# A change to a kernel

A Trainium2 kernel in raw Bass. Each change is traced through the code before it is run; then its result is given, and at the end why.

## The inputs

From the reference program:

~~~python
kernel_name = 'mk_vit_tower_cls_d1_tok_img1024_r4_28602a'
~~~

The reference program's inputs, by name, type and shape:

~~~text
x: float32 [8, 512, 256, 4]
cls_tok: float32 [1, 1, 256]
L0_tok_weight: float32 [256, 4]
L0_tok_weighted_sum: float32 [256, 256]
L0_attn_WQ: float32 [256, 256]
L0_attn_WK: float32 [256, 256]
L0_attn_WV: float32 [256, 256]
L0_attn_WO: float32 [256, 256]
L0_ffn_router_w: float32 [256, 8]
L0_ffn_router_b: float32 [8]
L0_ffn_w1: float32 [8, 256, 64]
L0_ffn_w2: float32 [8, 64, 1024]
L0_ffn_lin2_w: float32 [1024, 256]
L0_ffn_lin2_b: float32 [256]
~~~

## The kernel

This version passes the check below. Parts that the changes do not touch are left out, as marked.

~~~python
from contextlib import ExitStack
import concourse.bass as bass
from concourse import mybir
ALU = mybir.AluOpType
ACT = mybir.ActivationFunctionType
AX_X = mybir.AxisListType.X
F32 = mybir.dt.float32
BF16 = mybir.dt.bfloat16
P = 128
B, S, IN, DD = 8, 512, 256, 4
D, NH, DK = 256, 16, 16
NE, RK, F = 8, 64, 1024
NT = S // P
KX = IN * DD // P
HT = D // P
NC = NE * RK // P
NF = F // P
CHUNKS = 4 * NT
EPS = 1e-5
MASKED = -1e30
Q_PART = (0, 0, 1, 1, 0, 2)
K_PART = (0, 1, 0, 1, 2, 0)
STACK = DK * len(Q_PART)
MAX_UNITS = [(qt, h, n) for qt, n in ((0, 4), (1, 2), (2, 1), (3, 1)) for h in range(0, NH, n)]
EXP_UNITS = [[(j, 1) for j in range(4)], [(j, 1) for j in range(4)], [(0, 2), (2, 2)], [(0, 4)]]
N_EXP = 4 * sum(len(u) for u in EXP_UNITS)
S_CLS, S_MAX, S_MT, S_EXP = 0, 1, 1 + len(MAX_UNITS), 2 + len(MAX_UNITS)
S_USES = S_EXP + N_EXP
MAX_FROM = 1
SLOTS = 3
CONSTS = 20
def tok_uses(t):
    return [("xt", t, 0), ("xt", t, 1), ("tok", t)]
UP_USES = [("zt1", 0), ("zt1", 1), ("qk", 0)]
def tail_uses(new, tiles):
    def filler(*uses):
        return list(uses) if new else []
    out = filler(("qk", 1)) + ([("bt", 3)] if tiles == NT else [])
    out += filler(("qk", 2)) + [("att", 0), ("att", 1)] + filler(("qk", 3))
    out += [("wo", t) for t in range(0, tiles, 2)]
    out += filler(("v", 0)) + [("zt2", 0), ("zt2", 1)] + filler(("v", 2)) + [("lt",)]
    if tiles < NT:
        return out + [("w1", 0), ("rt",), ("tt", 0)]
    return out + [("w1", 0), ("rt",), ("w1", 1), ("w1", 2), ("tt", 0), ("w1", 3), ("tt", 1), ("tt", 2), ("tt", 3)]
def attention_uses(new):
    out = tok_uses(0) + tok_uses(1)[0:2] if new else []
    for q in range(4):
        if new and q + 1 < NT:
            out.append(("tok", q + 1))
        if q:
            out.append(("bt", q - 1))
        if new and q + 2 < NT:
            out += tok_uses(q + 2)[0:2]
    return out + (UP_USES if new else [])
W2_USES = [("w2", f) for f in range(NF)]
PRO_ORDER = (
    [("ws", 0), ("ws", 1), ("wt",), ("wrep",)] + [("wtok", k) for k in range(KX)]
# ... lines 58 to 60 left out
BODY_ORDER = W2_USES + attention_uses(True) + tail_uses(True, NT)
LAST_ORDER = W2_USES + attention_uses(False) + tail_uses(False, NT)
BODY_USES = len(BODY_ORDER)
assert BODY_USES % SLOTS == 0 and S_USES % SLOTS == 0
OFFSET = {"pro": {u: n for n, u in enumerate(PRO_ORDER)},
# ... lines 66 to 68 left out
def wait(eng, sem, value):
    if isinstance(value, int) and value <= 0:
        return
    eng.wait_ge(sem, value)
def first(b):
    return isinstance(b, int) and b == 0
def brought_up(nb):
    return ("pro", 0) if first(nb) else ("body", nb - 1)
def tail_of(b):
    if isinstance(b, int):
        return ("pro", 0) if b == 0 else ("body", b - 1) if b < B else ("last", B - 1)
    return ("body", b - 1)
def units_of(c):
    n = S_EXP + sum(len(EXP_UNITS[k % NT]) for k in range(c))
    return [(n + i, j, w) for i, (j, w) in enumerate(EXP_UNITS[c % NT])]
class Steps:
    def __init__(self, eng, sem):
        self.eng, self.sem, self.base, self.n = eng, sem, 0, 0
# ... lines 87 to 90 left out
    def loop(self, turn, per):
        self.start = self.n
        self.base, self.n = self.start + turn * per, 0
    def end(self, turns, per):
        assert self.n == per, (self.n, per)
        self.base, self.n = 0, self.start + turns * per
def build(nc, x, cls_tok, weight, wsum, WQ, WK, WV, WO, rw, rb, w1, w2, lw, lb, out):
    ctx = ExitStack()
    with ctx:
        def sb(name, shape, dt=F32):
            return ctx.enter_context(nc.sbuf_tensor(name, shape, dt))
        def sem(name):
            return ctx.enter_context(nc.semaphore(name))
        bank = [ctx.enter_context(nc.psum_tensor(f"bank{i}", [P, 512], F32)) for i in range(8)]
        scratch = nc.dram_tensor("qk_parts", (3, 4 * P, S), BF16, kind="Internal").ap()
# ... lines 106 to 118 left out
        wv = sb("wv", [P, HT, D])
# ... lines 120 to 122 left out
        w1_sb = sb("w1_sb", [P, HT, NE * RK])
        w2_sb = sb("w2_sb", [P, NC, F])
        lw_sb = sb("lw_sb", [P, NF, D])
        bias = sb("bias", [P, D])
# ... lines 127 to 133 left out
        x1 = sb("x1", [P, NT, D])
        x1b = sb("x1b", [P, NT, D])
        z = sb("z", [P, NT, D])
        zT = sb("zT", [P, HT, S])
        aT = sb("aT", [P, HT, S])
        stats = sb("stats", [P, NT, 6])
        mv = sb("mv", [P, 3, NT])
        veps = sb("veps", [P, NT])
        rstd = sb("rstd", [P, NT])
        qT = sb("qT", [P, HT, S])
        parts = sb("parts", [P, 3, 4, S], BF16)
        qs = sb("qs", [P, NH, S], BF16)
        ks = sb("ks", [P, NH, S], BF16)
        va = sb("va", [P, NT, NH, 2 * DK])
        cs = sb("cs", [P, NT, NH])
# ... lines 149 to 151 left out
        mT = sb("mT", [P, S], BF16)
# ... lines 153 to 186 left out
        hc_ready = sem("hc_ready")
        var_ready, rstd_ready = sem("var_ready"), sem("rstd_ready")
        z_ready = sem("z_ready")
        first_ready, second_ready, third_ready = sem("first_ready"), sem("second_ready"), sem("third_ready")
        scr_w, scr_r = sem("scr_w"), sem("scr_r")
        mhl_ready, cs_ready, pcls_ready, ocls_ready = (
            sem(n) for n in ("mhl_ready", "cs_ready", "pcls_ready", "ocls_ready"))
        qs_max = sem("qs_max")
# ... lines 195 to 200 left out
        lin_full, out_ready, out_stored = sem("lin_full"), sem("out_ready"), sem("out_stored")
        def d_at(part, name, b):
            n = OFFSET[part][name]
            i, k = n % SLOTS, n // SLOTS
            return bank[5 + i], d_full[i], d_free[i], k if part == "pro" else b * (BODY_USES // SLOTS) + k
        def s_at(n, b):
            i, k = n % SLOTS, n // SLOTS
            return bank[i], s_full[i], s_free[i], b * (S_USES // SLOTS) + k
        def written(eng, part, name, b):
            ps, full, free, k = d_at(part, name, b)
            eng.wait_ge(full, k + 1)
            return ps, free
        def taken(eng, part, name, b):
            ps, full, free, k = d_at(part, name, b)
            eng.wait_ge(free, k + 1)
        def scored(eng, n, b):
            ps, full, free, k = s_at(n, b)
            eng.wait_ge(full, k + 1)
            return ps, free
        def score_taken(eng, n, b):
            ps, full, free, k = s_at(n, b)
            eng.wait_ge(free, k + 1)
        block = ctx.enter_context(nc.Block())
        @block.sync
        def _(sp):
            def load_x(b, t):
# ... lines 227 to 231 left out
            def stack(b):
                wait(sp, scr_r, 2 * len(Q_PART) * 16 * b)
                for p, ready in enumerate((first_ready, second_ready, third_ready)):
                    sp.wait_ge(ready, 4 * b + 4)
# ... lines 236 to 245 left out
            def store(b):
                sp.wait_ge(out_ready, 4 * b + 5)
                sp.dma_start(out[b, 1:, :].rearrange("(t p) d -> p t d", p=P), x1b[:, :, :]).then_inc(out_stored, 16)
# ... lines 249 to 268 left out
            def turn(b, new=True):
                if new:
                    load_x(b + 1, 0)
                    load_x(b + 1, 1)
                if first(b):
                    sp.wait_ge(out_ready, 1)
                    sp.dma_start(out[:, 0, :], x1b[0:B, 0, :]).then_inc(out_stored, 16)
                else:
                    store(b - 1)
                if new:
                    load_x(b + 1, 2)
                    load_x(b + 1, 3)
                    stack(b + 1)
# ... lines 282 to 288 left out
        def _(pool):
            G = nc.gpsimd
# ... lines 291 to 325 left out
            def rsqrt(n, tiles):
                pool.wait_ge(var_ready, n + 1)
                G.tensor_tensor(rstd[:, 0:tiles], veps[:, 0:tiles], minus_half[:, 0:tiles], ALU.pow).then_inc(rstd_ready, 1)
# ... lines 329 to 357 left out
            def turn(part, b, new=True):
                cls_values(b)
                if new:
                    rsqrt(2 * b + 3, NT)
                    third_parts(b + 1, (0, 1))
                rsqrt(2 * b + 4 if new else 2 * b + 3, NT)
                if new:
                    third_parts(b + 1, (2, 3))
                add_bias(part, b, b + 1, NT)
# ... lines 367 to 371 left out
        def _(act):
            A = nc.scalar
            def copy(part, name, b, dst, src):
                ps, free = written(act, part, name, b)
                A.activation(dst, src(ps), ACT.Copy).then_inc(free, 1)
# ... lines 377 to 383 left out
            def second_part(part, b, i):
                taken(act, part, ("qk", i), b)
                A.activation(parts[:, 1, i, :], rest[:, i % 2, :], ACT.Copy).then_inc(second_ready, 1)
            def v_tiles(part, b, t):
                copy(part, ("v", t), b, va[:, t:t + 2, :, 0:DK], lambda ps: ps[:, :].rearrange("p (t h d) -> p t h d", t=2, d=DK))
            def tT_tile(part, b, t):
                copy(part, ("tt", t), b, tT[:, :, t * P:(t + 1) * P], lambda ps: ps[:, :].rearrange("p (c n) -> p c n", c=NC))
            def tail(part, b, nb, new, tiles):
                if new:
                    first_part(part, b, nb, 0)
                    first_part(part, b, nb, 1)
                    second_part(part, b, 0)
                    first_part(part, b, nb, 2)
                    second_part(part, b, 1)
                copy(part, ("att", 0), b, aT[:, 0, 0:tiles * P], lambda ps: ps[:, 0:tiles * P])
                if new:
                    second_part(part, b, 2)
                    first_part(part, b, nb, 3)
                    if part == "pro":
                        act.wait_ge(va_set, 1)
                    v_tiles(part, b, 0)
                copy(part, ("zt2", 0), b, aT[:, 0, 0:tiles * P], lambda ps: ps[:, 0:tiles * P])
                if new:
                    second_part(part, b, 3)
                    v_tiles(part, b, 2)
                copy(part, ("lt",), b, lgT[0:NE, 0:tiles * P], lambda ps: ps[0:NE, 0:tiles * P])
                taken(act, part, ("rt",), b)
                A.activation(lg[:, 0:tiles, :], lg[:, 0:tiles, :], ACT.Exp).then_inc(lexp, 1)
                for t in range(tiles):
                    tT_tile(part, b, t)
            def gelus(part, b, n):
                for f in range(NF):
                    if f < 3:
                        wait(act, lin_full, b)
                    else:
                        act.wait_ge(g_used, (NF - 1) * b + f - 2)
# ... lines 420 to 436 left out
            def turn(part, b, n, new=True):
                copy_h(b)
                gelus(part, b, n)
                act.wait_ge(cs_ready, b + 1)
                wait(act, ocls_ready, b)
                A.activation(pcls[:, :, :], cs[:, :, :], ACT.Exp, scale=DK ** -0.5).then_inc(pcls_ready, 1)
                for c in range(CHUNKS):
                    exps(b, c)
                tail(part, b, b + 1, new, NT)
# ... lines 446 to 460 left out
        def _(dve):
            V = nc.vector
            step = Steps(dve, dve_step)
            def layer_norm(n, src, tiles, meanwhile=None):
                even, odd = stats[:, 0:tiles, 0:3], stats[:, 0:tiles, 3:6]
                mean, dif, var = mv[:, 0, 0:tiles], mv[:, 1, 0:tiles], mv[:, 2, 0:tiles]
                V.tensor_tensor(mean, even[:, :, 1], odd[:, :, 1], ALU.add)
                V.tensor_tensor(dif, even[:, :, 1], odd[:, :, 1], ALU.subtract)
                step(V.tensor_tensor(var, even[:, :, 2], odd[:, :, 2], ALU.add))
                V.tensor_scalar(mean, mean, 0.5, None, ALU.mult)
                V.tensor_scalar(var, var, 1.0 / D, EPS, ALU.mult, ALU.add)
                step(V.scalar_tensor_tensor(out=dif, in0=dif, scalar=0.25, in1=dif, op0=ALU.mult, op1=ALU.mult))
                V.tensor_tensor(veps[:, 0:tiles], var, dif, ALU.add).then_inc(var_ready, 1)
                if meanwhile:
                    meanwhile()
                dve.wait_ge(rstd_ready, n + 1)
                for t in range(tiles):
                    ins = V.tensor_scalar(z[:, t, :], src[:, t, :], mv[:, 0, t:t + 1], rstd[:, t:t + 1], ALU.subtract, ALU.mult)
                ins.then_inc(z_ready, 1)
            def copy(part, name, b, dst, src):
                ps, free = written(dve, part, name, b)
                V.tensor_copy(dst, src(ps)).then_inc(free, 1)
            def take_x(part, b, t, half):
                copy(part, ("xt", t, half), b, xT[:, 2 * (t % 2) + half, :], lambda ps: ps[:, :])
            def take_h(part, b, t):
                if part != "pro" and t == 0:
                    dve.wait_ge(hc_ready, b + 1)
                copy(part, ("tok", t), b, hn[:, t, :], lambda ps: ps[:, 0:D])
                taken(dve, part, ("tok", t), b)
                step(V.bn_stats(stats[:, t, :], hn[:, t, :]))
            def split(part, b, nb, j):
                dve.wait_ge(first_ready, 4 * nb + j + 1)
                wait(dve, third_ready, 4 * nb + j - 1)
                ps, free = written(dve, part, ("qk", j), b)
                V.tensor_tensor(rest[:, j % 2, :], ps[:, :], parts[:, 0, j, :], ALU.subtract).then_inc(free, 1)
            def take_z(part, b):
                copy(part, ("zt1", 0), b, zT[:, 0, :], lambda ps: ps[:, :])
                copy(part, ("zt1", 1), b, zT[:, 1, :], lambda ps: ps[:, :])
            def take_group(b, q):
                dve.wait_ge(pv_full, 4 * b + q + 1)
                V.tensor_copy(ot[:, q % 2, :], bank[3 + q % 2][:, :]).then_inc(ot_ready, 1)
            def normalise(part, b, q):
                if q == 0:
                    dve.wait_ge(ocls_ready, b + 1)
                ps, free = written(dve, part, ("bt", q), b)
                group = ps[:, :].rearrange("p (t h d) -> p t h d", t=NT, h=4)
                wait(dve, at_ready, 4 * b + q)
                V.tensor_tensor(num[:, :, :, :], group[:, :, :, 0:DK + 1], ocls[:, :, 4 * q:4 * q + 4, :], ALU.add).then_inc(free, 1)
                taken(dve, part, ("bt", q), b)
                V.reciprocal(rden[:, :, :], num[:, :, :, DK]).then_inc(num_ready, 1)
                dve.wait_ge(num_ready, 4 * b + q + 1)
                o = at[:, :, 4 * DK * q:4 * DK * (q + 1)].rearrange("p t (h d) -> p t h d", h=4)
                r = rden[:, :, :].rearrange("p t (h a) -> p t h a", a=1).broadcast_to([P, NT, 4, DK])
                V.tensor_tensor(o, num[:, :, :, 0:DK], r, ALU.mult).then_inc(at_ready, 1)
# ... lines 515 to 518 left out
                def over_experts(a):
                    return a[:, 0:tiles].rearrange("p (t a) -> p t a", a=1).broadcast_to([P, tiles, NE])
# ... lines 521 to 539 left out
                step(V.tensor_reduce(rank[:, 0:tiles, :], gt, AX_X, ALU.add))
                step(V.scalar_tensor_tensor(out=mw[:, 0:tiles, :], in0=rank[:, 0:tiles, :], scalar=2.0,
                                            in1=own_lg, op0=ALU.is_lt, op1=ALU.mult))
            def tail(part, b, j, new, tiles):
                if new:
                    split(part, b, j, 0)
                if tiles == NT:
                    take_group(b, 3)
                if new:
                    split(part, b, j, 1)
                if tiles == NT:
                    normalise(part, b, 3)
                copy(part, ("att", 1), b, aT[:, 1, 0:tiles * P], lambda ps: ps[:, 0:tiles * P])
                if new:
                    split(part, b, j, 2)
                for t in range(0, tiles, 2):
                    w = min(2, tiles)
                    if part != "pro" and t == 0:
                        dve.wait_ge(hc_ready, b + 1)
                        dve.wait_ge(x1b_ready, b + 1)
                    ps, free = written(dve, part, ("wo", t), b)
                    V.tensor_tensor(x1[:, t:t + w, :], ps[:, 0:w * D].rearrange("p (t d) -> p t d", t=w), hc[:, t:t + w, :],
                                    ALU.add).then_inc(free, 1)
                    taken(dve, part, ("wo", t), b)
                    for i in range(t, t + w):
                        ins = V.bn_stats(stats[:, i, :], x1[:, i, :])
                    step(ins)
                n = {"pro": 2, "last": 2 * B + 1}[part] if part != "body" else 2 * b + 4
                layer_norm(n, x1, tiles, (lambda: split(part, b, j, 3)) if new else None)
                copy(part, ("zt2", 1), b, aT[:, 1, 0:tiles * P], lambda ps: ps[:, 0:tiles * P])
                if new:
                    dve.wait_ge(third_ready, 4 * j + 4)
                router(part, b, j, tiles)
                for t in range(tiles):
                    if t >= 2:
                        written(dve, part, ("tt", t - 2), b)
                    ps, free = written(dve, part, ("w1", t), b)
                    V.tensor_tensor(tm[:, t % 2, :].rearrange("p (e r) -> p e r", r=RK), ps[:, :].rearrange("p (e r) -> p e r", r=RK),
                                    mw[:, t, :].rearrange("p (e a) -> p e a", a=1).broadcast_to([P, NE, RK]), ALU.mult).then_inc(free, 1)
            def finish(b, tiles):
                dve.wait_ge(lin_full, b + 1)
                dve.wait_ge(x1b_ready, b + 1)
                for t in range(tiles):
                    V.tensor_tensor(x1b[:, t, :], bank[3 + t // 2][:, D * (t % 2):D * (t % 2 + 1)], x1b[:, t, :], ALU.add).then_inc(out_ready, 1)
            def maxima(b):
                ps, free = scored(dve, S_CLS, b)
                wait(dve, pcls_ready, b)
                V.tensor_copy(cs[:, :, :], ps[:, 0:NT * NH].rearrange("p (t h) -> p t h", h=NH)).then_inc(free, 1)
                for i, (qt, h, w) in enumerate(MAX_UNITS):
                    n = P * (qt + 1)
                    ps, free = scored(dve, S_MAX + i, b)
                    V.tensor_reduce(top[:, qt, h:h + w], ps[:, 0:w * n].rearrange("p (h n) -> p h n", h=w), AX_X, ALU.max).then_inc(free, 1)
                for u in (S_CLS, S_MT - 3, S_MT - 2, S_MT - 1):
                    score_taken(dve, u, b)
                hi, lo = mhl[:, :, 0:NH], mhl[:, :, NH:2 * NH]
                step(V.tensor_tensor(top[:, :, :], top[:, :, :], cs[:, :, :], ALU.max))
                step(V.tensor_copy(hi, top[:, :, :]))
                V.tensor_tensor(lo, top[:, :, :], hi, ALU.subtract).then_inc(mhl_ready, 1)
                dve.wait_ge(mhl_ready, b + 1)
                step(V.tensor_tensor(msum[:, :, :], hi, lo, ALU.add))
                V.tensor_tensor(cs[:, :, :], cs[:, :, :], msum[:, :, :], ALU.subtract).then_inc(cs_ready, 1)
            def max_rows(b):
                ps, free = scored(dve, S_MT, b)
                V.tensor_copy(mT[STACK:P, :], ps[STACK:P, :]).then_inc(free, 1)
                score_taken(dve, S_MT, b)
                for q in range(4):
                    V.tensor_copy(qs[STACK:P, 4 * q:4 * q + 4, :],
                                  mT[STACK:P, :].rearrange("p (a t) -> p a t", a=1).broadcast_to([P - STACK, 4, S])).then_inc(qs_max, 1)
            def turn(part, b, tiles, new=True):
                maxima(b)
                max_rows(b)
                if new:
                    take_x(part, b, 0, 0)
                    take_x(part, b, 0, 1)
                    take_h(part, b, 0)
                    take_x(part, b, 1, 0)
                    take_x(part, b, 1, 1)
                finish(b, tiles)
                for q in range(4):
                    if q:
                        take_group(b, q - 1)
                    if new and q + 1 < NT:
                        take_h(part, b, q + 1)
                    if new and q + 2 == NT:
                        layer_norm(2 * b + 3, hn, NT)
                    if q:
                        normalise(part, b, q - 1)
                    if new and q + 2 < NT:
                        take_x(part, b, q + 2, 0)
                        take_x(part, b, q + 2, 1)
                if new:
                    take_z(part, b)
                tail(part, b, b + 1, new, NT)
            dve.wait_ge(consts, CONSTS)
            V.tensor_copy(identb[:, :], ident[:, :]).then_inc(identb_ready, 1)
# ... lines 635 to 669 left out
        def _(pe):
            T = nc.tensor
            def d_bank(part, name, b):
                ps, full, free, k = d_at(part, name, b)
                wait(pe, free, k)
                return ps, full
            def s_bank(n, b):
                ps, full, free, k = s_at(n, b)
                wait(pe, free, k)
                return ps, full
            def transpose_tiles(part, name, b, src, tiles):
                for ht in range(HT):
                    ps, full = d_bank(part, (name, ht), b)
                    for t in range(tiles):
                        ins = T.transpose(ps[:, t * P:(t + 1) * P], src[:, t, ht * P:(ht + 1) * P], ident[:, :])
                    ins.then_inc(full, 1)
            def xt(part, b, t, half):
                nb = 0 if part == "pro" else b + 1
                if half == 0:
                    pe.wait_ge(x_full[t % 2], 32 * nb + 16 * (t // 2) + 16)
                ps, full = d_bank(part, ("xt", t, half), b)
                for k in range(4):
                    ins = T.transpose(ps[:, k * P:(k + 1) * P], xin[:, t % 2, (4 * half + k) * P:(4 * half + k + 1) * P], ident[:, :])
                ins.then_inc(full, 1)
            def tok(part, b, t, quarter):
                if quarter % 2 == 0:
                    taken(pe, part, ("xt", t, quarter // 2), b)
                if quarter == 0:
                    ps, full = d_bank(part, ("tok", t), b)
                else:
                    ps, full, _, _ = d_at(part, ("tok", t), b)
                for k in (2 * quarter, 2 * quarter + 1):
                    ins = T.matmul(ps[:, 0:D], xT[:, 2 * (t % 2) + k // 4, (k % 4) * P:(k % 4 + 1) * P], wtok[:, k, :],
                                   start=(k == 0), stop=(k == KX - 1), skip_group_check=True)
                if quarter == 3:
                    ins.then_inc(full, 1)
            def project(part, name, b, lhs, rhs, width):
                ps, full = d_bank(part, name, b)
                for k in range(HT):
                    ins = T.matmul(ps[:, 0:width], lhs(k), rhs(k), start=(k == 0), stop=(k == HT - 1))
                ins.then_inc(full, 1)
            def bring_up(part, b):
                def zt1(ht):
                    ps, full = d_bank(part, ("zt1", ht), b)
                    for t in range(NT):
                        ins = T.transpose(ps[:, t * P:(t + 1) * P], z[:, t, ht * P:(ht + 1) * P], ident[:, :])
                    ins.then_inc(full, 1)
                def qk0():
                    both(part, "zt1", b)
                    qk_tile(part, b, 0)
                def after_norm():
                    pe.wait_ge(z_ready, 2 if part == "pro" else 2 * b + 4)
                    zt1(0)
                return [after_norm, lambda: zt1(1), qk0]
            def qk_tile(part, b, j):
                project(part, ("qk", j), b, lambda k: wq[:, k, j * P:(j + 1) * P], lambda k: zT[:, k, :], S)
            def back(part, b, q):
                pe.wait_ge(ot_ready, 4 * b + q + 1)
                ps, full = d_bank(part, ("bt", q), b)
                for t in range(NT):
                    ins = T.transpose(ps[:, t * P:(t + 1) * P], ot[:, q % 2, t * P:(t + 1) * P], ident[:, :])
                ins.then_inc(full, 1)
            def both(part, name, b):
                taken(pe, part, (name, 0), b)
                taken(pe, part, (name, 1), b)
            def pair(part, name, b, t0, tiles, src, w):
                ps, full = d_bank(part, (name, t0), b)
                for t in range(t0, min(t0 + 2, tiles)):
                    for k in range(HT):
                        ins = T.matmul(ps[:, D * (t - t0):D * (t - t0 + 1)], src[:, k, t * P:(t + 1) * P], w[:, k, :],
                                       start=(k == 0), stop=(k == HT - 1))
                ins.then_inc(full, 1)
            def w1_tile(part, b, t):
                project(part, ("w1", t), b, lambda k: aT[:, k, t * P:(t + 1) * P], lambda k: w1_sb[:, k, :], NE * RK)
            def weighted(part, b, t):
                taken(pe, part, ("w1", t), b)
                ps, full = d_bank(part, ("tt", t), b)
                for c in range(NC):
                    ins = T.transpose(ps[:, c * P:(c + 1) * P], tm[:, t % 2, c * P:(c + 1) * P], ident[:, :])
                ins.then_inc(full, 1)
            def tail(part, b, new, tiles):
                if tiles == NT:
                    values(b, CHUNKS - 1)
                if new:
                    qk_tile(part, b, 1)
                if tiles == NT:
                    back(part, b, 3)
                if new:
                    qk_tile(part, b, 2)
                if tiles == NT:
                    pe.wait_ge(at_ready, 4 * b + 4)
                else:
                    pe.wait_ge(vcls_ready, 2)
                transpose_tiles(part, "att", b, at, tiles)
                if new:
                    qk_tile(part, b, 3)
                both(part, "att", b)
                for t in range(0, tiles, 2):
                    pair(part, "wo", b, t, tiles, aT, wo)
                if new:
                    pair(part, "v", b, 0, NT, zT, wv)
                pe.wait_ge(z_ready, 2 * b + 5 if part == "body" else {"pro": 3, "last": 2 * B + 2}[part])
                transpose_tiles(part, "zt2", b, z, tiles)
                if new:
                    pair(part, "v", b, 2, NT, zT, wv)
                both(part, "zt2", b)
                if part == "pro":
                    pe.wait_ge(ffn_in, 64)
                ps, full = d_bank(part, ("lt",), b)
                for k in range(HT):
                    ins = T.matmul(ps[0:NE, 0:tiles * P], rw_sb[:, k, :], aT[:, k, 0:tiles * P], start=(k == 0), stop=(k == HT - 1))
                ins.then_inc(full, 1)
                w1_tile(part, b, 0)
                taken(pe, part, ("lt",), b)
                ps, full = d_bank(part, ("rt",), b)
                for t in range(tiles):
                    ins = T.transpose(ps[:, t * P:(t + 1) * P], lgT[:, t * P:(t + 1) * P], ident[:, :])
                ins.then_inc(full, 1)
                if tiles == NT:
                    w1_tile(part, b, 1)
                    w1_tile(part, b, 2)
                weighted(part, b, 0)
                if tiles == NT:
                    w1_tile(part, b, 3)
                    for t in range(1, NT):
                        weighted(part, b, t)
            def ffn_mid(part, b, f, n, between=lambda: None):
                if f == 0:
                    for t in range(n // P):
                        taken(pe, tail_of(b)[0], ("tt", t), tail_of(b)[1])
                    if first(b):
                        pe.wait_ge(ffn_w, 32)
                ps, full = d_bank(part, ("w2", f), b)
                for c in range(NC):
                    ins = T.matmul(ps[:, 0:n], w2_sb[:, c, f * P:(f + 1) * P], tT[:, c, 0:n], start=(c == 0), stop=(c == NC - 1),
                                   skip_group_check=True)
                    if c < NC - 1:
                        between()
                ins.then_inc(full, 1)
                between()
            def ffn_out(part, b, f, n, between=lambda: None):
                taken(pe, part, ("w2", f), b)
                if f == 0:
                    wait(pe, ot_ready, 4 * b)
                for t in range(n // P):
                    ins = T.matmul(bank[3 + t // 2][:, D * (t % 2):D * (t % 2 + 1)], g[:, f % 3, t * P:(t + 1) * P], lw_sb[:, f, :],
                                   start=(f == 0 and t % 2 == 0), stop=(f == NF - 1), skip_group_check=True)
                    if t < n // P - 1:
                        between()
                ins.then_inc(g_used if f < NF - 1 else lin_full, 1)
                between()
            def cls_scores(b):
                ps, full = s_bank(S_CLS, b)
                part, turn_ = brought_up(b)
                taken(pe, part, ("qk", 1), turn_)
                if first(b):
                    pe.wait_ge(kblk_ready, 1)
                def tile(qt):
                    for ht in range(HT):
                        ins = T.matmul(ps[:, qt * NH:(qt + 1) * NH], qT[:, ht, qt * P:(qt + 1) * P], kblk[:, ht, :],
                                       start=(ht == 0), stop=(ht == HT - 1), skip_group_check=True)
                    if qt == NT - 1:
                        ins.then_inc(full, 1)
                return iter([lambda qt=qt: tile(qt) for qt in range(NT)])
            def max_unit(b, i):
                qt, h0, w = MAX_UNITS[i]
                n = P * (qt + 1)
                ps, full = s_bank(S_MAX + i, b)
                if i == 0:
                    pe.wait_ge(scr_r, 2 * len(Q_PART) * 16 * (b + 1))
                for j in range(w):
                    T.matmul(ps[:, j * n:(j + 1) * n], qs[0:STACK, h0 + j, qt * P:(qt + 1) * P], ks[0:STACK, h0 + j, 0:n],
                             start=True, stop=False, skip_group_check=True)
                    ins = T.matmul(ps[:, (j + 1) * n - P:(j + 1) * n], identb[:, :], maskq[:, :],
                                   start=False, stop=True, skip_group_check=True)
                ins.then_inc(full, 1)
            def turn_maxima(b):
                pe.wait_ge(mhl_ready, b + 1)
                ps, full = s_bank(S_MT, b)
                for t in range(NT):
                    ins = T.matmul(ps[STACK:P, t * P:(t + 1) * P], mhl[:, t, :], identb[:, :], start=True, stop=True)
                ins.then_inc(full, 1)
# ... lines 852 to 860 left out
            def values(b, c):
                q, kt = c // NT, c % NT
                n = S - P * kt
                for u, _, _ in units_of(c):
                    score_taken(pe, u, b)
                if kt == 0:
                    if q < 2:
                        pe.wait_ge(out_ready, 4 * b + 1)
                    else:
                        pe.wait_ge(ot_ready, 4 * b + q - 1)
                for j in range(4):
                    ins = T.matmul(bank[3 + q % 2][32 * j:32 * j + 32, P * kt:S], va[:, kt, 4 * q + j, :], pt[:, c % 2, j, 0:n],
                                   start=(kt == 0), stop=(kt == NT - 1), skip_group_check=True)
                ins.then_inc(pv_full if kt == NT - 1 else pv_used, 1)
            def nothing():
                pass
            def attend_group(part, b, q, new):
                c = NT * q
                pe.wait_ge(qs_max, 4 * b + q + 1)
                units = [[lambda c=c, u=u: exp_unit(b, c, *u) for u in units_of(c)] for c in range(c, c + NT)]
                tok_step = [lambda i=i: tok(part, b, q + 1, i) for i in range(4)] if new and q + 1 < NT else [nothing] * 4
                back_step = (lambda: back(part, b, q - 1)) if q else nothing
                before = (lambda: values(b, c - 1)) if q else nothing
                x_step = [lambda i=i: xt(part, b, q + 2, i) for i in range(2)] if new and q + 2 < NT else [nothing] * 2
                up = bring_up(part, b) if new and q + 1 == NT else [nothing] * 3
                for item in (
                        units[0][0], tok_step[0], units[0][1], before, units[0][2], tok_step[1], units[0][3], tok_step[2],
                        units[1][0], lambda: values(b, c), units[1][1], tok_step[3], units[1][2], back_step, up[0],
                        units[1][3], x_step[0], up[1], units[2][0], lambda: values(b, c + 1), units[2][1], x_step[1], up[2],
                        units[3][0], lambda: values(b, c + 2)):
                    item()
            def turn(part, b, n, new=True):
                units = iter(range(len(MAX_UNITS)))
                cls_tiles = cls_scores(b)
                def one_unit():
                    for i in units:
                        max_unit(b, i)
                        break
                def one_cls_tile():
                    for tile in cls_tiles:
                        tile()
                        break
                for f in range(NF - 1):
                    between = one_unit if f >= MAX_FROM else one_cls_tile
                    ffn_mid(part, b, f, n, between)
                    if f:
                        ffn_out(part, b, f - 1, n, between)
                for i in units:
                    max_unit(b, i)
                ffn_mid(part, b, NF - 1, n)
                if new:
                    xt(part, b, 0, 0)
                    xt(part, b, 0, 1)
                turn_maxima(b)
                ffn_out(part, b, NF - 2, n)
                if new:
                    for i in range(4):
                        tok(part, b, 0, i)
                    xt(part, b, 1, 0)
                    xt(part, b, 1, 1)
                ffn_out(part, b, NF - 1, n)
                for q in range(4):
                    attend_group(part, b, q, new)
                tail(part, b, new, NT)
# ... lines 925 to 944 left out
            transpose_tiles("pro", "czt", 0, z, 1)
# ... lines 946 to 974 left out
INPUTS = ["x", "cls_tok", "L0_tok_weight", "L0_tok_weighted_sum", "L0_attn_WQ", "L0_attn_WK", "L0_attn_WV", "L0_attn_WO",
          "L0_ffn_router_w", "L0_ffn_router_b", "L0_ffn_w1", "L0_ffn_w2", "L0_ffn_lin2_w", "L0_ffn_lin2_b"]
def kernel(**inputs):
# ... lines 978 to 982 left out
    for name in INPUTS:
# ... lines 984 to 987 left out
        args.append(nc.dram_tensor("in_" + name, a.shape, mybir.dt.from_np(a.dtype), kind="ExternalInput").ap())
    args.append(nc.dram_tensor("out_h", (B, S + 1, D), F32, kind="ExternalOutput").ap())
# ... lines 990 to 993 left out
~~~

## The check

Each version is built for the chip and then run in the instruction-level simulator with its race detector on. The run must end, and the outputs must be finite and agree with the reference within bounds. A version can fail by a data race, a semaphore race, a deadlock, NaN or inf, wrong values, a read of memory that it has not written, or a refusal by the build. The simulator fills memory that was never written with NaN and refuses most reads of bytes that still belong to an earlier tile.

## Change 1, to the kernel above

~~~diff
--- before.py
+++ after.py
@@ -24,7 +24,9 @@
 MAX_UNITS = [(qt, h, n) for qt, n in ((0, 4), (1, 2), (2, 1), (3, 1)) for h in range(0, NH, n)]
 EXP_UNITS = [[(j, 1) for j in range(4)], [(j, 1) for j in range(4)], [(0, 2), (2, 2)], [(0, 4)]]
 N_EXP = 4 * sum(len(u) for u in EXP_UNITS)
-S_CLS, S_MAX, S_MT, S_EXP = 0, 1, 1 + len(MAX_UNITS), 2 + len(MAX_UNITS)
+S_CLS, S_W1, S_MAX = 0, 1, NT
+S_MT = S_MAX + len(MAX_UNITS)
+S_EXP = S_MT + 1
 S_USES = S_EXP + N_EXP
 MAX_FROM = 1
 SLOTS = 3
@@ -38,20 +40,22 @@
     out = filler(("qk", 1)) + ([("bt", 3)] if tiles == NT else [])
     out += filler(("qk", 2)) + [("att", 0), ("att", 1)] + filler(("qk", 3))
     out += [("wo", t) for t in range(0, tiles, 2)]
-    out += filler(("v", 0)) + [("zt2", 0), ("zt2", 1)] + filler(("v", 2)) + [("lt",)]
+    out += filler(("v", 0), ("v", 2)) + [("zt2", 0), ("zt2", 1), ("lt",)]
     if tiles < NT:
         return out + [("w1", 0), ("rt",), ("tt", 0)]
-    return out + [("w1", 0), ("rt",), ("w1", 1), ("w1", 2), ("tt", 0), ("w1", 3), ("tt", 1), ("tt", 2), ("tt", 3)]
+    return out + [("rt",), ("w1", 3)] + [("tt", t) for t in range(tiles)]
 def attention_uses(new):
     out = tok_uses(0) + tok_uses(1)[0:2] if new else []
     for q in range(4):
         if new and q + 1 < NT:
             out.append(("tok", q + 1))
+        elif new:
+            out += [("zt1", 0), ("zt1", 1)]
         if q:
             out.append(("bt", q - 1))
         if new and q + 2 < NT:
             out += tok_uses(q + 2)[0:2]
-    return out + (UP_USES if new else [])
+    return out + ([("qk", 0)] if new else [])
 W2_USES = [("w2", f) for f in range(NF)]
 PRO_ORDER = (
     [("ws", 0), ("ws", 1), ("wt",), ("wrep",)] + [("wtok", k) for k in range(KX)]
@@ -139,6 +143,7 @@
         stats = sb("stats", [P, NT, 6])
         mv = sb("mv", [P, 3, NT])
         veps = sb("veps", [P, NT])
+        shift = sb("shift", [P, NT])
         rstd = sb("rstd", [P, NT])
         qT = sb("qT", [P, HT, S])
         parts = sb("parts", [P, 3, 4, S], BF16)
@@ -187,6 +192,7 @@
         hc_ready = sem("hc_ready")
         var_ready, rstd_ready = sem("var_ready"), sem("rstd_ready")
         z_ready = sem("z_ready")
+        shift_ready, z_late_ready = sem("shift_ready"), sem("z_late_ready")
         first_ready, second_ready, third_ready = sem("first_ready"), sem("second_ready"), sem("third_ready")
         scr_w, scr_r = sem("scr_w"), sem("scr_r")
         mhl_ready, cs_ready, pcls_ready, ocls_ready = (
@@ -205,6 +211,8 @@
             return bank[5 + i], d_full[i], d_free[i], k if part == "pro" else b * (BODY_USES // SLOTS) + k
         def s_at(n, b):
             i, k = n % SLOTS, n // SLOTS
+            if not first(b) or n >= S_MAX:
+                k -= 1
             return bank[i], s_full[i], s_free[i], b * (S_USES // SLOTS) + k
         def written(eng, part, name, b):
             ps, full, free, k = d_at(part, name, b)
@@ -220,6 +228,10 @@
         def score_taken(eng, n, b):
             ps, full, free, k = s_at(n, b)
             eng.wait_ge(free, k + 1)
+        def w1_at(part, t, b):
+            if part == "pro" or t == NT - 1:
+                return d_at(part, ("w1", t), b)
+            return s_at(t, B) if part == "last" else s_at(S_W1 + t, b + 1)
         block = ctx.enter_context(nc.Block())
         @block.sync
         def _(sp):
@@ -402,10 +414,15 @@
                     if part == "pro":
                         act.wait_ge(va_set, 1)
                     v_tiles(part, b, 0)
+                    second_part(part, b, 3)
+                if tiles == NT:
+                    act.wait_ge(shift_ready, b + 1)
+                    for t in (2, 3):
+                        ins = A.activation(z[:, t, :], x1[:, t, :], ACT.Identity, scale=rstd[:, t:t + 1], bias=shift[:, t:t + 1])
+                    ins.then_inc(z_late_ready, 1)
+                if new:
+                    v_tiles(part, b, 2)
                 copy(part, ("zt2", 0), b, aT[:, 0, 0:tiles * P], lambda ps: ps[:, 0:tiles * P])
-                if new:
-                    second_part(part, b, 3)
-                    v_tiles(part, b, 2)
                 copy(part, ("lt",), b, lgT[0:NE, 0:tiles * P], lambda ps: ps[0:NE, 0:tiles * P])
                 taken(act, part, ("rt",), b)
                 A.activation(lg[:, 0:tiles, :], lg[:, 0:tiles, :], ACT.Exp).then_inc(lexp, 1)
@@ -461,7 +478,7 @@
         def _(dve):
             V = nc.vector
             step = Steps(dve, dve_step)
-            def layer_norm(n, src, tiles, meanwhile=None):
+            def layer_norm(n, src, tiles, shared=False):
                 even, odd = stats[:, 0:tiles, 0:3], stats[:, 0:tiles, 3:6]
                 mean, dif, var = mv[:, 0, 0:tiles], mv[:, 1, 0:tiles], mv[:, 2, 0:tiles]
                 V.tensor_tensor(mean, even[:, :, 1], odd[:, :, 1], ALU.add)
@@ -471,10 +488,11 @@
                 V.tensor_scalar(var, var, 1.0 / D, EPS, ALU.mult, ALU.add)
                 step(V.scalar_tensor_tensor(out=dif, in0=dif, scalar=0.25, in1=dif, op0=ALU.mult, op1=ALU.mult))
                 V.tensor_tensor(veps[:, 0:tiles], var, dif, ALU.add).then_inc(var_ready, 1)
-                if meanwhile:
-                    meanwhile()
                 dve.wait_ge(rstd_ready, n + 1)
-                for t in range(tiles):
+                if shared:
+                    V.scalar_tensor_tensor(out=shift[:, :], in0=mean, scalar=-1.0, in1=rstd[:, :], op0=ALU.mult,
+                                           op1=ALU.mult).then_inc(shift_ready, 1)
+                for t in range(2 if shared else tiles):
                     ins = V.tensor_scalar(z[:, t, :], src[:, t, :], mv[:, 0, t:t + 1], rstd[:, t:t + 1], ALU.subtract, ALU.mult)
                 ins.then_inc(z_ready, 1)
             def copy(part, name, b, dst, src):
@@ -540,18 +558,23 @@
                 step(V.tensor_reduce(rank[:, 0:tiles, :], gt, AX_X, ALU.add))
                 step(V.scalar_tensor_tensor(out=mw[:, 0:tiles, :], in0=rank[:, 0:tiles, :], scalar=2.0,
                                             in1=own_lg, op0=ALU.is_lt, op1=ALU.mult))
+            def take_cls(nb):
+                wait(dve, pcls_ready, nb)
+                ps, free = scored(dve, S_CLS, nb)
+                V.tensor_copy(cs[:, :, :], ps[:, 0:NT * NH].rearrange("p (t h) -> p t h", h=NH)).then_inc(free, 1)
             def tail(part, b, j, new, tiles):
-                if new:
-                    split(part, b, j, 0)
                 if tiles == NT:
                     take_group(b, 3)
                 if new:
+                    split(part, b, j, 0)
                     split(part, b, j, 1)
                 if tiles == NT:
                     normalise(part, b, 3)
+                if new:
+                    split(part, b, j, 2)
                 copy(part, ("att", 1), b, aT[:, 1, 0:tiles * P], lambda ps: ps[:, 0:tiles * P])
                 if new:
-                    split(part, b, j, 2)
+                    split(part, b, j, 3)
                 for t in range(0, tiles, 2):
                     w = min(2, tiles)
                     if part != "pro" and t == 0:
@@ -565,15 +588,17 @@
                         ins = V.bn_stats(stats[:, i, :], x1[:, i, :])
                     step(ins)
                 n = {"pro": 2, "last": 2 * B + 1}[part] if part != "body" else 2 * b + 4
-                layer_norm(n, x1, tiles, (lambda: split(part, b, j, 3)) if new else None)
+                layer_norm(n, x1, tiles, tiles == NT)
                 copy(part, ("zt2", 1), b, aT[:, 1, 0:tiles * P], lambda ps: ps[:, 0:tiles * P])
                 if new:
+                    take_cls(j)
                     dve.wait_ge(third_ready, 4 * j + 4)
                 router(part, b, j, tiles)
                 for t in range(tiles):
                     if t >= 2:
                         written(dve, part, ("tt", t - 2), b)
-                    ps, free = written(dve, part, ("w1", t), b)
+                    ps, full, free, k = w1_at(part, t, b)
+                    dve.wait_ge(full, k + 1)
                     V.tensor_tensor(tm[:, t % 2, :].rearrange("p (e r) -> p e r", r=RK), ps[:, :].rearrange("p (e r) -> p e r", r=RK),
                                     mw[:, t, :].rearrange("p (e a) -> p e a", a=1).broadcast_to([P, NE, RK]), ALU.mult).then_inc(free, 1)
             def finish(b, tiles):
@@ -582,9 +607,6 @@
                 for t in range(tiles):
                     V.tensor_tensor(x1b[:, t, :], bank[3 + t // 2][:, D * (t % 2):D * (t % 2 + 1)], x1b[:, t, :], ALU.add).then_inc(out_ready, 1)
             def maxima(b):
-                ps, free = scored(dve, S_CLS, b)
-                wait(dve, pcls_ready, b)
-                V.tensor_copy(cs[:, :, :], ps[:, 0:NT * NH].rearrange("p (t h) -> p t h", h=NH)).then_inc(free, 1)
                 for i, (qt, h, w) in enumerate(MAX_UNITS):
                     n = P * (qt + 1)
                     ps, free = scored(dve, S_MAX + i, b)
@@ -602,19 +624,24 @@
                 ps, free = scored(dve, S_MT, b)
                 V.tensor_copy(mT[STACK:P, :], ps[STACK:P, :]).then_inc(free, 1)
                 score_taken(dve, S_MT, b)
-                for q in range(4):
-                    V.tensor_copy(qs[STACK:P, 4 * q:4 * q + 4, :],
-                                  mT[STACK:P, :].rearrange("p (a t) -> p a t", a=1).broadcast_to([P - STACK, 4, S])).then_inc(qs_max, 1)
+            def spread_rows(q):
+                V.tensor_copy(qs[STACK:P, 4 * q:4 * q + 4, :],
+                              mT[STACK:P, :].rearrange("p (a t) -> p a t", a=1).broadcast_to([P - STACK, 4, S])).then_inc(qs_max, 1)
             def turn(part, b, tiles, new=True):
                 maxima(b)
                 max_rows(b)
+                spread_rows(0)
                 if new:
                     take_x(part, b, 0, 0)
                     take_x(part, b, 0, 1)
+                spread_rows(1)
+                finish(b, tiles)
+                spread_rows(2)
+                spread_rows(3)
+                if new:
                     take_h(part, b, 0)
                     take_x(part, b, 1, 0)
                     take_x(part, b, 1, 1)
-                finish(b, tiles)
                 for q in range(4):
                     if q:
                         take_group(b, q - 1)
@@ -622,13 +649,13 @@
                         take_h(part, b, q + 1)
                     if new and q + 2 == NT:
                         layer_norm(2 * b + 3, hn, NT)
+                    if new and q + 1 == NT:
+                        take_z(part, b)
                     if q:
                         normalise(part, b, q - 1)
                     if new and q + 2 < NT:
                         take_x(part, b, q + 2, 0)
                         take_x(part, b, q + 2, 1)
-                if new:
-                    take_z(part, b)
                 tail(part, b, b + 1, new, NT)
             dve.wait_ge(consts, CONSTS)
             V.tensor_copy(identb[:, :], ident[:, :]).then_inc(identb_ready, 1)
@@ -721,6 +748,8 @@
                     pe.wait_ge(z_ready, 2 if part == "pro" else 2 * b + 4)
                     zt1(0)
                 return [after_norm, lambda: zt1(1), qk0]
+            def nothing():
+                pass
             def qk_tile(part, b, j):
                 project(part, ("qk", j), b, lambda k: wq[:, k, j * P:(j + 1) * P], lambda k: zT[:, k, :], S)
             def back(part, b, q):
@@ -740,9 +769,14 @@
                                        start=(k == 0), stop=(k == HT - 1))
                 ins.then_inc(full, 1)
             def w1_tile(part, b, t):
-                project(part, ("w1", t), b, lambda k: aT[:, k, t * P:(t + 1) * P], lambda k: w1_sb[:, k, :], NE * RK)
+                ps, full, free, used = w1_at(part, t, b)
+                wait(pe, free, used)
+                for k in range(HT):
+                    ins = T.matmul(ps[:, :], aT[:, k, t * P:(t + 1) * P], w1_sb[:, k, :], start=(k == 0), stop=(k == HT - 1))
+                ins.then_inc(full, 1)
             def weighted(part, b, t):
-                taken(pe, part, ("w1", t), b)
+                _, _, weighted_tile, k = w1_at(part, t, b)
+                pe.wait_ge(weighted_tile, k + 1)
                 ps, full = d_bank(part, ("tt", t), b)
                 for c in range(NC):
                     ins = T.transpose(ps[:, c * P:(c + 1) * P], tm[:, t % 2, c * P:(c + 1) * P], ident[:, :])
@@ -768,10 +802,13 @@
                     pair(part, "wo", b, t, tiles, aT, wo)
                 if new:
                     pair(part, "v", b, 0, NT, zT, wv)
+                    pair(part, "v", b, 2, NT, zT, wv)
                 pe.wait_ge(z_ready, 2 * b + 5 if part == "body" else {"pro": 3, "last": 2 * B + 2}[part])
+                if tiles == NT:
+                    pe.wait_ge(z_late_ready, b + 1)
                 transpose_tiles(part, "zt2", b, z, tiles)
                 if new:
-                    pair(part, "v", b, 2, NT, zT, wv)
+                    cls_scores(0 if part == "pro" else b + 1, part, b)
                 both(part, "zt2", b)
                 if part == "pro":
                     pe.wait_ge(ffn_in, 64)
@@ -785,14 +822,10 @@
                 for t in range(tiles):
                     ins = T.transpose(ps[:, t * P:(t + 1) * P], lgT[:, t * P:(t + 1) * P], ident[:, :])
                 ins.then_inc(full, 1)
-                if tiles == NT:
-                    w1_tile(part, b, 1)
-                    w1_tile(part, b, 2)
-                weighted(part, b, 0)
-                if tiles == NT:
-                    w1_tile(part, b, 3)
-                    for t in range(1, NT):
-                        weighted(part, b, t)
+                for t in range(1, tiles):
+                    w1_tile(part, b, t)
+                for t in range(tiles):
+                    weighted(part, b, t)
             def ffn_mid(part, b, f, n, between=lambda: None):
                 if f == 0:
                     for t in range(n // P):
@@ -818,19 +851,16 @@
                         between()
                 ins.then_inc(g_used if f < NF - 1 else lin_full, 1)
                 between()
-            def cls_scores(b):
-                ps, full = s_bank(S_CLS, b)
-                part, turn_ = brought_up(b)
-                taken(pe, part, ("qk", 1), turn_)
-                if first(b):
+            def cls_scores(nb, part, b):
+                taken(pe, part, ("qk", 1), b)
+                if first(nb):
                     pe.wait_ge(kblk_ready, 1)
-                def tile(qt):
+                ps, full = s_bank(S_CLS, nb)
+                for qt in range(NT):
                     for ht in range(HT):
                         ins = T.matmul(ps[:, qt * NH:(qt + 1) * NH], qT[:, ht, qt * P:(qt + 1) * P], kblk[:, ht, :],
-                                       start=(ht == 0), stop=(ht == HT - 1), skip_group_check=True)
-                    if qt == NT - 1:
-                        ins.then_inc(full, 1)
-                return iter([lambda qt=qt: tile(qt) for qt in range(NT)])
+                                       start=(ht == 0), stop=(ht == HT - 1))
+                ins.then_inc(full, 1)
             def max_unit(b, i):
                 qt, h0, w = MAX_UNITS[i]
                 n = P * (qt + 1)
@@ -872,8 +902,6 @@
                     ins = T.matmul(bank[3 + q % 2][32 * j:32 * j + 32, P * kt:S], va[:, kt, 4 * q + j, :], pt[:, c % 2, j, 0:n],
                                    start=(kt == 0), stop=(kt == NT - 1), skip_group_check=True)
                 ins.then_inc(pv_full if kt == NT - 1 else pv_used, 1)
-            def nothing():
-                pass
             def attend_group(part, b, q, new):
                 c = NT * q
                 pe.wait_ge(qs_max, 4 * b + q + 1)
@@ -884,24 +912,19 @@
                 x_step = [lambda i=i: xt(part, b, q + 2, i) for i in range(2)] if new and q + 2 < NT else [nothing] * 2
                 up = bring_up(part, b) if new and q + 1 == NT else [nothing] * 3
                 for item in (
-                        units[0][0], tok_step[0], units[0][1], before, units[0][2], tok_step[1], units[0][3], tok_step[2],
-                        units[1][0], lambda: values(b, c), units[1][1], tok_step[3], units[1][2], back_step, up[0],
-                        units[1][3], x_step[0], up[1], units[2][0], lambda: values(b, c + 1), units[2][1], x_step[1], up[2],
-                        units[3][0], lambda: values(b, c + 2)):
+                        units[0][0], tok_step[0], units[0][1], before, units[0][2], tok_step[1], up[0], units[0][3], tok_step[2], up[1],
+                        units[1][0], units[1][1], lambda: values(b, c), tok_step[3], units[1][2], back_step,
+                        units[1][3], x_step[0], up[2], units[2][0], units[2][1], lambda: values(b, c + 1),
+                        units[3][0], x_step[1], lambda: values(b, c + 2)):
                     item()
             def turn(part, b, n, new=True):
                 units = iter(range(len(MAX_UNITS)))
-                cls_tiles = cls_scores(b)
                 def one_unit():
                     for i in units:
                         max_unit(b, i)
                         break
-                def one_cls_tile():
-                    for tile in cls_tiles:
-                        tile()
-                        break
                 for f in range(NF - 1):
-                    between = one_unit if f >= MAX_FROM else one_cls_tile
+                    between = one_unit if f >= MAX_FROM else nothing
                     ffn_mid(part, b, f, n, between)
                     if f:
                         ffn_out(part, b, f - 1, n, between)
@@ -913,12 +936,12 @@
                     xt(part, b, 0, 1)
                 turn_maxima(b)
                 ffn_out(part, b, NF - 2, n)
+                ffn_out(part, b, NF - 1, n)
                 if new:
                     for i in range(4):
                         tok(part, b, 0, i)
                     xt(part, b, 1, 0)
                     xt(part, b, 1, 1)
-                ffn_out(part, b, NF - 1, n)
                 for q in range(4):
                     attend_group(part, b, q, new)
                 tail(part, b, new, NT)
~~~

### Trace

1. The hunks, in order.
- S numbering: `S_CLS, S_W1, S_MAX = 0, 1, NT`, on banks 0-2.
- D order (banks 5-7): `v` 2 moves before `zt2`, `w1` 0-2 leave, and `zt1` precedes `bt` 2.
- New `shift`, `shift_ready` and `z_late_ready`.
- `s_at` subtracts one from k; `w1_at` is new.
- ACT tail: `second_part` 3 moves up, z tiles 2 and 3 are computed here, and `v` 2 comes before `zt2`.
- DVE `layer_norm` gains `shared`. `take_cls` moves into the tail, and the splits are reordered.
- DVE turn: `spread_rows` is separate, `finish` comes earlier, and `take_z` comes before `normalise` 2.
- PE: `w1_tile`, `weighted`, `cls_scores` in the tail, the item order in `attend_group`, and `ffn_out` 7 before `tok` 0.

2. S counts. `MAX_UNITS` has 4+8+16+16 = 44 entries, so `S_MT` = 48, `S_EXP` = 49 and `S_USES` = 93 = 3·31.
- At b=0, n=0 gives bank 0, k=0. Units 1-3 are never issued, because the prologue's `w1` goes through `d_at`. n=4 gives bank 1, k=0; n=5 gives bank 2, k=0; n=6 gives bank 0, k=1. The last units, 90, 91 and 92, all get k=29.
- At b=1, n=0, 1, 2 give 31-1 = 30, and n=3 gives bank 0, k=31.
- For "last", `s_at(t, B)` gives 247 on banks 0-2. Turn 7 ended at 217+29 = 246.
The counts are contiguous. A symbolic b makes `first` false, which is right for b of at least 1; the loop's bounds are left out.

3. D order against PE issue.
- Body count: `w1` loses three uses, so divisibility by 3 is kept.
- Turn: w2 0-7, xt00, xt01, tok0, xt10, xt11. The moved `ffn_out` uses banks 3/4 and no D use.
- q=3 issues up[0], up[1], `back_step`, up[2], that is zt1 0, zt1 1, bt 2, qk 0. `attention_uses` gives the same order.
- Tail: qk1, bt3, qk2, att0, att1, qk3, wo0, wo2, v0, v2, zt2 0, zt2 1, lt, rt, w1 3, tt0-3. This equals `tail_uses`.
- The prologue with tiles=1 issues lt, w1 0, rt, tt 0, which also matches. The lines that build `OFFSET` are left out.

4. Does the end of the tail deadlock?
- Bank sharing is three uses back: w1 3 follows zt2 1, tt0 follows lt, tt1 follows rt, tt2 follows w1 3, and tt3 follows tt0.
- tt2 needs DVE's t=3 product. That needs `written(... ("tt", 1))`, issued before tt2, and w1 3, issued earlier still.
- `w1_tile` 2 in the body (n=3, bank 0) needs `take_cls`. DVE reaches it after the zt2 1 copy, and PE has already issued both zt2 and `cls_scores`.
- In tm, t=2 waits for tt0, which PE issues after w1 3 with no dependence on t=2.
No cycle.

5. Splits. Could `split` 3 before `layer_norm` block the Pool? It waits for `third_ready` of 4nb+2, thirds 0 and 1. The Pool's printed turn runs `third_parts(b + 1, (0, 1))` before the second `rsqrt`.
- Split 2 needs qk2. That bank follows qk0, freed by split 0, which now follows `take_group` 3. The group needs `values(b, CHUNKS - 1)`, first in PE's tail.
- qk3 follows qk2, freed by split 2, and v0 follows qk3, freed by split 3.
- ACT's `second_part` 3 needs split 3 only, and it precedes the `shift_ready` wait, so DVE's `third_ready` 4j+4 can arrive.
The body is free of a cycle. The prologue's Pool order is left out.

6. Split normalisation. DVE computes `shift` = -mean·rstd after `rstd_ready`. mean was finished before the `step` on dif. ACT computes scale·x + bias with Identity, giving (x-mean)·rstd. The Trainium skill gives ACTIVATE [128,1] pointer operands for scale and bias.
- Counts: `shared` holds in body turns and last, once each, so `shift_ready` is b+1 at turn b. The prologue skips it on both DVE and ACT.
- x1 and rstd reach ACT through DVE's increment.
- Overwrites: the Pool's next rstd follows the next `var_ready`. DVE sends that after its zt2 1 copy, whose fill followed `pe.wait_ge(z_late_ready, b + 1)`. The same chain protects shift, x1 and the next DVE write of z.
- ACT's z write against PE's zt1 reads: DVE had waited for both zt1 fills in `take_z`.
Closed.

7. `v` 2 behind the ACT wait. lt's bank follows v2, which ACT frees after z tiles 2 and 3. Those need the norm, hence wo0 and wo2, issued before v0. zt2 1 follows v0, already copied. No cycle.

8. `cls_scores` and cs.
- `taken(pe, part, ("qk", 1), b)` follows split 1, which waited for `first_ready`. The qT writer, `first_part`, is partly left out, but this is the wait the old position had too, and qk 1 of the same bring-up is named.
- Next qT writes need the next tail's qk0, filled after these matmuls.
- The groups in bank 0 run one after another, so a later start clears bits only of finished sums.
- `take_cls` waits for `pcls_ready` nb, set by ACT after reading cs in turn nb-1. `maxima` still waits for `S_CLS` taken before reading cs.
- `kblk_ready` is now waited for in the prologue tail; its producer is left out, so its position cannot be checked.

9. DVE turn.
- `finish` waits for `lin_full`, now issued by PE before `tok` 0, so the reversed order agrees on both engines. PE's xt01 precedes `turn_maxima`, so `take_x` 0 cannot block.
- `spread_rows` keeps the four increments in q order.
- `take_z` at q=3 needs zt1. zt1 0 follows xt31 and zt1 1 follows tok3, both freed earlier, and z comes from the norm at q=2.
- bt2 follows bt1, freed by `normalise` 1 at q=2. `take_group` 2 needs values(b,11), issued before up[0].

10. Exp units. 2_1 reuses the bank of 1_2, before values(c+1). Chunk c+1's exponentials need only values(c-1) to release pt, and that is `before`. 3_0 reuses 1_3. In the next group, 0_2 reuses 3_0, whose pt slot values(c+1) released. The body of `exps` is partly left out; the issue order leaves room under two pt slots.

11. Bookkeeping. `step` calls per turn are unchanged: three in `maxima`, two per norm, and `shift` uses its own semaphore. So `assert self.n == per` still holds for the printed calls. `s_free` is incremented by ACT and then DVE, but each DVE `w1` increment follows a PE fill that waited for ACT's earlier count. The new `shift` holds 16 bytes a partition.

12. Weighing. No fault was found. The riskiest new access is ACT's write of z tiles 2 and 3, closed by `pe.wait_ge(z_late_ready, b + 1)` and the chain through zt2. What remains is the unseen prologue order around `kblk_ready`. The forecast is a pass.

Verdict before the run: it passes the check (chance of passing: 84 in 100).

### Result

The version passed the check.

## Why change 1 passed

A near version deadlocked:

~~~text
DeadlockException: Deadlock detected!
simulate(): machine quiescent with 25 timeline(s) still parked — deadlock:
  Core 0: PE waits for ACT, ACT waits for PE.
  The program has branches, so an instruction said to be still to come may never run.
  Core 0: PE is stuck at I-3133 (Matmult, kernel.py:773): s_free0 (Sem103) is 30 and must be >= 31. ACT I-669 (Activation, kernel.py:448) would add 1, but comes 39 instructions after I-586, where ACT is stuck; 62 more instructions would add to it.
  Core 0: ACT is stuck at I-586 (Activation, ker
~~~

From that version to this one:

~~~diff
--- before.py
+++ after.py
@@ -559,4 +559,8 @@
                 step(V.scalar_tensor_tensor(out=mw[:, 0:tiles, :], in0=rank[:, 0:tiles, :], scalar=2.0,
                                             in1=own_lg, op0=ALU.is_lt, op1=ALU.mult))
+            def take_cls(nb):
+                wait(dve, pcls_ready, nb)
+                ps, free = scored(dve, S_CLS, nb)
+                V.tensor_copy(cs[:, :, :], ps[:, 0:NT * NH].rearrange("p (t h) -> p t h", h=NH)).then_inc(free, 1)
             def tail(part, b, j, new, tiles):
                 if tiles == NT:
@@ -588,4 +592,5 @@
                 copy(part, ("zt2", 1), b, aT[:, 1, 0:tiles * P], lambda ps: ps[:, 0:tiles * P])
                 if new:
+                    take_cls(j)
                     dve.wait_ge(third_ready, 4 * j + 4)
                 router(part, b, j, tiles)
@@ -603,7 +608,4 @@
                     V.tensor_tensor(x1b[:, t, :], bank[3 + t // 2][:, D * (t % 2):D * (t % 2 + 1)], x1b[:, t, :], ALU.add).then_inc(out_ready, 1)
             def maxima(b):
-                ps, free = scored(dve, S_CLS, b)
-                wait(dve, pcls_ready, b)
-                V.tensor_copy(cs[:, :, :], ps[:, 0:NT * NH].rearrange("p (t h) -> p t h", h=NH)).then_inc(free, 1)
                 for i, (qt, h, w) in enumerate(MAX_UNITS):
                     n = P * (qt + 1)
~~~

The easiest place to break is bank 0 in the tail. `cls_scores` fills it as `S_CLS` of the next turn. `w1_tile` 2 then takes it again as `S_W1 + 2` = 3 through `w1_at`.

For nb = 1 these are uses 30 and 31, so the second waits for `s_free0` >= 31. Turn 0 gives 30 frees: units 0, 3, ..., 90 are 31, less the unissued 3. The 31st must be the copy of `S_CLS`.

This version keeps it right with `take_cls(j)`, before `router` and the product loop. DVE gets there after the zt2 1 copy, whose transposes PE issues before `cls_scores`.

The near version copied `S_CLS` in `maxima`, in the next turn. DVE must first leave the tail. Its t = 2 product needs tt 0, which PE issues only after `w1_tile` 2.

The message shows this count: "s_free0 (Sem103) is 30 and must be >= 31", at a Matmult that is likely the first of `w1_tile` 2. ACT, stuck at I-586, is likely waiting for tt 0. The message names ACT I-669 as an adder; the missing DVE copy follows from the code, as the printed message is cut.

Rule, from the code: a bank's previous reader must be reachable without what its next writer has yet to issue.

On a chip. No chip run of this version is shown, and a pass in the simulator leaves that open.

The trace in hindsight. The forecast was right. Step 4 decided it: "`w1_tile` 2 in the body (n=3, bank 0) needs `take_cls`", closed by DVE's position. Step 2's counts (30, then 31) match the near version's message. Step 12 named ACT's z write as riskiest, yet step 4 had already closed the place that broke.

One false step: 8 says "the next tail's qk0". `qk0` is issued by `bring_up` in `attend_group` at q = 3, as step 3 itself has it; the order needed still holds.

Steps 2, 3, 5, 8, 10 and 12 rest partly on left-out lines: the symbolic b, `OFFSET`, the prologue's Pool order, `first_part`, `exps` and the place of `kblk_ready`. The pass settles these for the simulator's run only.

To carry over. When a use of a rotating PSUM bank moves earlier on PE, check that the previous use's reader stands ahead of every wait that needs PE to get past the bank's refill.
